# A change to a kernel

A Trainium2 kernel in raw Bass. Each change is traced through the code before it is run; then its result is given, and at the end why.

## The inputs

From the reference program:

~~~python
kernel_name = 'mk_decoder_preln_d1_seqx_r4_ad7e61'
~~~

The reference program's inputs, by name, type and shape:

~~~text
x: float32 [8, 256, 512]
ctx_2048: float32 [8, 256, 512]
L0_attn_Wq: float32 [512, 512]
L0_attn_bq: float32 [512]
L0_attn_Wk: float32 [512, 512]
L0_attn_bk: float32 [512]
L0_attn_Wv: float32 [512, 512]
L0_attn_bv: float32 [512]
L0_attn_Wo: float32 [512, 512]
L0_attn_bo: float32 [512]
L0_xattn_ssm_kernel: float32 [32, 512]
L0_xattn_D: float32 [32]
L0_ffn_Wr: float32 [512, 12]
L0_ffn_br: float32 [12]
L0_ffn_w1: float32 [12, 512, 1280]
L0_ffn_b1: float32 [12, 1280]
L0_ffn_w2: float32 [12, 1280, 512]
L0_ffn_b2: float32 [12, 512]
L0_ffn_Wp1: float32 [512, 256]
L0_ffn_bp1: float32 [256]
L0_ffn_Wp2: float32 [256, 1]
L0_ffn_bp2: float32 [1]
~~~

## The kernel

This version passes the check below. Parts that the changes do not touch are left out, as marked.

~~~python
from contextlib import ExitStack
import concourse.bass as bass
from concourse import mybir
F32 = mybir.dt.float32
F32R = mybir.dt.float32r
I32 = mybir.dt.int32
BF16 = mybir.dt.bfloat16
U32 = mybir.dt.uint32
ACT = mybir.ActivationFunctionType
ALU = mybir.AluOpType
AX_X = mybir.AxisListType.X
P = 128
B, S, D = 8, 256, 512
KD = D // P
TPB = S // P
NT = B * TPB
HEADS = 16
HD = D // HEADS
START, RECENT = 26, 64
NK = START + RECENT
SCALE = float(HD) ** -0.5
EPS = 1e-5
# ... lines 23 to 34 left out
GROUP = 4
# ... lines 36 to 44 left out
WS = KD * FF + KF * D
WC = 512
# ... lines 47 to 60 left out
HALVES = 2
BH = B // HALVES
C_GRP = C_TRASH + 1
NCONST = C_GRP + 2 * BH - 1
def view(ap, off, dims):
    return bass.AP(tensor=ap.tensor, offset=ap.offset + off, ap=[ap.ap[0]] + [list(d) for d in dims])
def bc(ap, n):
    return bass.AP(tensor=ap.tensor, offset=ap.offset, ap=[list(d) for d in ap.ap] + [[0, n]])
class Steps:
    def __init__(self, eng, sem, base=0):
        self.eng, self.sem, self.base, self.n = eng, sem, base, 0
    def do(self, ins):
        self.n += 1
        ins.then_inc(self.sem, 1)
        self.eng.wait_ge(self.sem, self.base + self.n)
def attention(nc, xs, cst, x, wqT, wkT, wvT, woT, bq, bk, bv, bo, consts, qe, taps, diag, kpad):
    with ExitStack() as ctx:
        def sb(name, shape, dt=F32):
            return ctx.enter_context(nc.sbuf_tensor(name, shape, dt))
        def psum(name, shape):
            return ctx.enter_context(nc.psum_tensor(name, shape, F32))
        def sem(name):
            return ctx.enter_context(nc.semaphore(name))
        whi = [sb(n, [P, KD * D], F32R) for n in ("wq_hi", "wk_hi", "wv_hi", "wo_hi")]
        wlo = [sb(n, [P, KD * D], F32R) for n in ("wq_lo", "wk_lo", "wv_lo", "wo_lo")]
# ... lines 86 to 94 stand in the diff
        qkb = sb("qkb", [P, 3, D])
        rc = sb("rc", [P, D])
        rs = sb("rs", [P, D])
        qT = sb("qT", [P, TPB, KD, P])
        kT = sb("kT", [P, KD, NK])
        vv = sb("vv", [NK, D])
        mx = sb("mx", [P, HEADS])
        nmx = sb("nmx", [P, TPB, HEADS])
        pm = sb("pm", [P, TPB, HEADS * NK])
        den = sb("den", [P, TPB, HEADS])
        rden = sb("rden", [P, TPB, HEADS])
        pT = sb("pT", [NK, HEADS * P])
        oh, ol = (sb(n, [P, KD, P], F32R) for n in ("oT_hi", "oT_lo"))
        yo = sb("yo", [P, D])
# ... lines 109 to 115 stand in the diff
        kp = pT[0:SH, 0:KPAD]
        bank = psum("bank", [P, 8, 512])
        ps_t = bank[:, 0]
# ... lines 119 to 125 stand in the diff
        std_ready = sem("std_ready")
        xn_ready = sem("xn_ready")
        w_rounded, w_split = sem("w_rounded_a"), sem("w_split")
        xh_ready, oh_ready = sem("xh_ready_a"), sem("oh_ready")
        xt_done = sem("xt_done")
        qkt_done = sem("qkt_done")
# ... lines 132 to 134 left out
        p_evac = sem("p_evac")
# ... lines 136 to 145 left out
        dve_step = sem("dve_step")
        pool_step = sem("pool_step")
        stats_done = sem("stats_done")
        aggr_done = sem("aggr_done")
# ... lines 150 to 152 left out
        rstd1_ready = sem("rstd1_ready")
        xn1_ready = sem("xn1_ready")
# ... lines 155 to 177 stand in the diff
        @block.sync
        def _(sp):
            xt = x.rearrange("b (t p) d -> p (b t) d", p=P)
            def load_x(i):
                part = slice(TPB * X_PARTS[i][0], TPB * X_PARTS[i][1])
                sp.dma_start(xs[:, part, :], xt[:, part, :]).then_inc(x_in[i], 16)
            def load_w(j, src, done):
                sp.dma_start(raw[j].rearrange("p (k n) -> p k n", k=KD),
                             src.rearrange("(k p) n -> p k n", p=P)).then_inc(done, 16)
            load_x(0)
            load_w(WQ_, wqT, wq_in)
# ... lines 189 to 197 stand in the diff
            sp.wait_ge(pad_ready, 1)
            sp.dma_start(kpad, kp).then_inc(pad_out, 16)
            sp.wait_ge(pad_out, 16)
        @block.scalar
# ... lines 202 to 208 stand in the diff
            def evac(done, n, dst, src):
                act.wait_ge(done, n)
                nc.scalar.activation(dst, src, ACT.Copy).then_inc(t_evac, 1)
            def round_w(j):
                act.wait_ge((wq_in, wk_in, wv_in, wo_in)[j], 16)
                for f in range(2):
                    part = slice(f * KD * D // 2, (f + 1) * KD * D // 2)
                    nc.scalar.activation(whi[j][:, part], raw[j][:, part], ACT.Copy)\
                        .then_inc(w_rounded, 1)
# ... lines 218 to 224 stand in the diff
                evac(qkt_done, 3 * b + t + 1, qT[:, t].rearrange("p k n -> p (k n)"), ps_t[:])
            def evac_k(b):
                evac(qkt_done, 3 * b + 3, kT[:], ps_t[:].rearrange("p (k n) -> p k n", k=KD)[:, :, 0:NK])
            def exps(b, t, halves=(0, 1), at=4):
                for f in halves:
                    act.wait_ge(nmx_ready, 4 * b + 2 * t + f + 1)
                    for s in range(8 * f, 8 * f + 8):
                        last = nc.scalar.activation(pm[:, t, s * NK:(s + 1) * NK],
                                                    bank[:, at + s // 4, (s % 4) * NK:(s % 4 + 1) * NK], ACT.Exp,
                                                    bias=nmx[:, t, s:s + 1], scale=SCALE,
                                                    accum_out=den[:, t, s:s + 1])
                    last.then_inc(exp_done, 1)
            def evac_pt(b, t):
                for f in range(2):
                    act.wait_ge(pt_done, 4 * b + 2 * t + f + 1)
                    nc.scalar.activation(view(pT[:], f * 8 * P, [[4 * P, 2], [1, 4 * P]]),
                                         ps_s[0:NK, 2 * f:2 * f + 2], ACT.Copy).then_inc(pt_evac, 1)
            def evac_n(b):
                act.wait_ge(nt_done, 2 * b + 1)
                nc.scalar.activation(q_tile(qe, b, 0), ps_tile(ps_t), ACT.Copy).then_inc(t_evac, 1)
# ... lines 245 to 266 stand in the diff
            round_w(WQ_)
# ... lines 268 to 284 stand in the diff
            evac_pt(b, 0)
            exps(b, 1, (1,), 0)
            evac_o(b, 0)
            evac_n(b - 1)
            evac_o(b, 1)
            evac_n(b)
        @block.gpsimd
        def _(pool):
            def rope(b, j, steps):
                idx = p_qkv(b, j)
                pool.wait_ge(p_evac, idx + 1)
                n = P if j < 2 else NK
                src = qkb[0:n, j]
# ... lines 298 to 306 left out
                steps.do(nc.gpsimd.tensor_tensor(full(rc[0:n]), full(src), cos, ALU.mult))
                nc.gpsimd.tensor_tensor(pair(out, 0), pair(rc[0:n], 0), pair(rs[0:n], 0), ALU.subtract)
                nc.gpsimd.tensor_tensor(pair(out, 1), pair(rc[0:n], 1), pair(rs[0:n], 1), ALU.add)\
                    .then_inc(roped, 1)
                pool.wait_ge(roped, roped_index(b, j) + 1)
            def roped_index(b, j):
# ... lines 313 to 375 stand in the diff
                    dve.wait_ge(w_rounded, 2 * j + f + 1)
                    nc.vector.tensor_tensor(wlo[j][:, part], raw[j][:, part], whi[j][:, part].bitcast(F32),
                                            ALU.subtract).then_inc(w_split, 1)
# ... lines 379 to 385 stand in the diff
            def low_o(b, t):
                dve.wait_ge(oh_ready, 2 * b + t + 1)
                nc.vector.tensor_tensor(ol[:], ps_o[:], oh[:].bitcast(F32), ALU.subtract).then_inc(o_evac, 1)
            def rope_first(j):
                dve.wait_ge(p_evac, j + 1)
                n = P if j < 2 else NK
                src, half_ = qkb[0:n, j], HD // 2
# ... lines 393 to 398 left out
                nc.vector.tensor_tensor(pair(rs[0:n], 0), pair(src, 1), sin, ALU.mult)
                nc.vector.tensor_tensor(pair(rs[0:n], 1), pair(src, 0), sin, ALU.mult)
                steps.do(nc.vector.tensor_tensor(full(rc[0:n]), full(src), cos, ALU.mult))
# ... lines 402 to 410 stand in the diff
                                            ALU.mult).then_inc(nmx_ready, 1)
            def softmax_sum(b, t, steps, halves=(0, 1)):
                for f in halves:
                    dve.wait_ge(exp_done, 4 * b + 2 * t + f + 1)
                    probs = view(half(pm, t, f), 0, [[NK, 8], [1, NK]])
# ... lines 416 to 428 stand in the diff
            def variance(b):
                dve.wait_ge(stats1_done, TPB * b + TPB)
                settle()
                for t in range(TPB):
                    nc.vector.bn_aggr(mv1[:, t], stats1[:, t]).then_inc(aggr1_done, 1)
                dve.wait_ge(aggr1_done, TPB * b + TPB)
                nc.vector.tensor_scalar(rstd1[:], mv1[:, :, 1], EPS, None, ALU.add).then_inc(var1_ready, 1)
            def normalise_1(b):
                dve.wait_ge(rstd1_ready, b + 1)
                if not isinstance(b, int) or b:
                    dve.wait_ge(nt_done, TPB * b)
                for t in range(TPB):
                    nc.vector.tensor_scalar(xn1[:, t], xs[:, TPB * b + t], mv1[:, t, 0:1], rstd1[:, t:t + 1],
                                            ALU.subtract, ALU.mult).then_inc(xn1_ready, 1)
# ... lines 443 to 521 stand in the diff
                if f == 0:
                    dve.wait_ge(pv_done, 2 * B - 1)
# ... lines 524 to 543 stand in the diff
        @block.tensor
        def _(pe):
            pe.wait_ge(c_in, 16)
            ident = cst[:, C_ID:C_ID + P]
# ... lines 548 to 571 stand in the diff
                        pe.wait_ge(w_split, 2 * j + k // 2 + 1)
                    part = slice(k * D, (k + 1) * D)
                    nc.tensor.matmul(out, hi[k], whi[j][:, part], start=(k == 0), stop=False)
                    nc.tensor.matmul(out, hi[k], wlo[j][:, part], start=False, stop=False)
                lo_wait()
# ... lines 577 to 596 stand in the diff
                    pe.wait_ge(t_evac, t_qk(b, 2) + 1)
                if free is None:
# ... lines 599 to 607 left out
            def p_t(b, t, f):
                pe.wait_ge(p_ready, 4 * b + 2 * t + f + 1)
                for h in range(8 * f, 8 * f + 8):
                    last = nc.tensor.transpose(ps_s[0:NK, h // 4, (h % 4) * P:(h % 4 + 1) * P],
                                               pm[:, t, h * NK:(h + 1) * NK], ident)
                last.then_inc(pt_done, 1)
            def p_v(b, t, last=False):
                if last and t:
                    pe.wait_ge(pt_evac_last, 2)
# ... lines 617 to 623 stand in the diff
                        head, at = 4 * k + g, (4 * g + k) * P
# ... lines 625 to 682 stand in the diff
            pe.wait_ge(exp_done, 4 * b + 3)
            p_v(b, 0)
            pe.wait_ge(pt_evac, 4 * b + 2)
# ... lines 686 to 697 stand in the diff
    with ExitStack() as ctx:
        def sb(name, shape, dt=F32):
            return ctx.enter_context(nc.sbuf_tensor(name, shape, dt))
        def sem(name):
            return ctx.enter_context(nc.semaphore(name))
# ... lines 703 to 709 left out
        stats = sb("stats_c", [P, NT, 6])
        mv = sb("mv_c", [P, NT, 2])
        rstd = sb("rstd_c", [P, NT])
        nmr = sb("nmr_c", [P, NT])
        power = sb("power_c", [P, 1])
        wr_sb = sb("wr_sb", [P, KD, HD])
        br_sb = sb("br_sb", [P, E])
        xn = sb("xn_c", [P, 2, D])
# ... lines 718 to 721 left out
        ps = ctx.enter_context(nc.psum_tensor("ps_b", [P, 8, 512], F32))
# ... lines 723 to 734 left out
        stats_done, aggr = sem("stats_done_c"), sem("aggr_c")
# ... lines 736 to 738 left out
        xt_done = sem("xt_done_c")
# ... lines 740 to 762 left out
        def _(sp):
# ... lines 764 to 774 left out
            def store(n):
                rows = slice(token_tile(n) * P, (token_tile(n) + 1) * P)
                sp.wait_ge(x2_ready, n + 1)
                sp.dma_start(x2d[rows], xs[:, token_tile(n)]).then_inc(x2_out, 16)
                sp.wait_ge(xn_ready, n + 1)
                sp.dma_start(xnd[rows], xn[:, n % 2]).then_inc(xn_out[n % 2], 16)
# ... lines 781 to 787 left out
            sp.dma_start(br_sb[:], br.partition_broadcast(P)).then_inc(small_in, 16)
# ... lines 789 to 804 left out
        def _(pool):
# ... lines 806 to 821 left out
            def inverse_std(n):
                pool.wait_ge(aggr, n + 1)
                r = rstd[:, n:n + 1]
                nc.gpsimd.tensor_scalar(r, mv[:, n, 1:2], EPS, None, ALU.add).then_inc(scaled, 1)
                pool.wait_ge(scaled, 2 * n + 1)
                nc.gpsimd.tensor_tensor(r, r, power[:], ALU.pow).then_inc(rstd_ready, 1)
                pool.wait_ge(rstd_ready, n + 1)
                m = nmr[:, n:n + 1]
                nc.gpsimd.tensor_tensor(m, mv[:, n, 0:1], r, ALU.mult).then_inc(scaled, 1)
# ... lines 831 to 848 left out
        def _(act):
# ... lines 850 to 868 left out
            def normalise(n):
                act.wait_ge(nmr_ready, n + 1)
                if n > 1:
                    act.wait_ge(xt_done, n - 1)
                    act.wait_ge(xn_out[n % 2], 16 * (n // 2))
                nc.scalar.activation(xn[:, n % 2], xs[:, token_tile(n)], ACT.Identity, bias=nmr[:, n:n + 1],
                                     scale=rstd[:, n:n + 1]).then_inc(xn_ready, 1)
            def evac_x(n):
                act.wait_ge(xt_done, n + 1)
                if n >= B:
                    act.wait_ge(lt_done, n // GROUP - 1)
                if n < IN_TURNED:
                    ins = nc.scalar.activation(split_row(xT[:, n % B]), gap_view(1), ACT.Copy)
                else:
                    ins = nc.scalar.activation(xT[:, n % B], ps[:, 2 + n % 2], ACT.Copy)
                ins.then_inc(xt_evac, 1)
                return ins
# ... lines 886 to 927 left out
        def _(pe):
# ... lines 929 to 950 left out
            def sum_t(n):
# ... lines 952 to 956 left out
                for l in range(LB):
                    at = (l * B + b) * S + t * P
                    last = nc.tensor.transpose(sums_slot(n, l), res[:, at:at + P], ident)
                last.then_inc(rt_done, 1)
            def x_t(n):
                pe.wait_ge(xn_ready, n + 1)
                free_banks(HALF + 7 + 2 * n if n < IN_TURNED else SH)
                if n > IN_TURNED + 1:
                    pe.wait_ge(xt_evac, n - 1)
                for k in range(KD):
                    last = nc.tensor.transpose(turned_slot(n, k), xn[:, n % 2, k * P:(k + 1) * P], ident)
                last.then_inc(xt_done, 1)
# ... lines 969 to 1016 left out
        def _(dve):
            v = nc.vector
            def contract(h):
# ... lines 1020 to 1034 left out
                v.tensor_reduce(view(res[:], h * CH, [[S, LB * B], [1, CH]]),
                                view(o, 0, [lb_o, [CH, CH], [1, CH]]), AX_X, ALU.add).then_inc(res_ready, 1)
# ... lines 1037 to 1049 left out
            def take_logits(g):
                dve.wait_ge(logit_done, g + 1)
                first = token_tile(GROUP * g)
# ... lines 1053 to 1075 left out
def route(nc, cst, prob, w_hi, w_lo, split_done, wcat, b2, b2_sb, b2_in, b2_ready, xnd, first, tabs):
    gidx, sidx, wt, eid, tstart_i, wexp = tabs
    gi, xg, gi_ready, g_in = first
    with ExitStack() as ctx:
        def sb(name, shape, dt=F32):
            return ctx.enter_context(nc.sbuf_tensor(name, shape, dt))
        def psum(name, shape):
            return ctx.enter_context(nc.psum_tensor(name, shape, F32))
        def sem(name):
            return ctx.enter_context(nc.semaphore(name))
# ... lines 1086 to 1102 left out
        PLACE, TILE = NT * P, NT * COLS
# ... lines 1104 to 1110 left out
        dve_step = sem("dve_step_r")
# ... lines 1112 to 1120 left out
        def value_hot(k):
            at = 2 * PLACE + (k % 2) * 2 * TILE
# ... lines 1123 to 1183 left out
        def _(dve):
            v = nc.vector
            steps = Steps(dve, dve_step)
# ... lines 1187 to 1294 left out
def experts(nc, cst, w_hi, w_lo, stage, stage_in, split_done, wcat, b2, b2_sb, b2_in, b2_ready, b1_sb, xnd, x2d, x2,
# ... lines 1296 to 1299 left out
    with ExitStack() as ctx:
        def sb(name, shape, dt=F32):
            return ctx.enter_context(nc.sbuf_tensor(name, shape, dt))
        def psum(name, shape):
            return ctx.enter_context(nc.psum_tensor(name, shape, F32))
        def sem(name):
            return ctx.enter_context(nc.semaphore(name))
# ... lines 1307 to 1319 left out
        ps_t = psum("ps_td", [P, 3, 512])
# ... lines 1321 to 1342 left out
        def _(sp):
            def load(e, slot):
                n = first_tile(sp, e - 1, 1)
                row = sp.snap(e * D) if not isinstance(e, int) else e * D
                for c in range(NCHUNK):
                    at = sp.snap(e * (P * WS) + c * WC)
# ... lines 1349 to 1362 left out
            for h in range(HALVES):
                part = slice(h * NT // HALVES, (h + 1) * NT // HALVES)
# ... lines 1365 to 1372 left out
        def _(dve):
            def split(e, c):
                n = e * NCHUNK + c
                at = (e % 2) * WS + c * WC
                hi, lo = (view(w[:], at, [[1, WC]]) for w in (w_hi, w_lo))
# ... lines 1378 to 1405 left out
        def _(pool):
# ... lines 1407 to 1409 left out
            def settle(k):
                nc.gpsimd.tensor_tensor(tick[:, k:k + 1], wt[:, 0:1], wt[:, 0:1], ALU.add)
# ... lines 1412 to 1467 left out
        def _(act):
# ... lines 1469 to 1471 left out
            def evac_x(i):
                act.wait_ge(x_done, i + 1)
                act.wait_ge(xl_ready, i + 1)
                nc.scalar.activation(xf[:], ps_x[:], ACT.Copy)
                nc.scalar.activation(xh[:], ps_x[:], ACT.Copy).then_inc(xh_ready, 1)
# ... lines 1477 to 1515 left out
        def _(pe):
# ... lines 1517 to 1521 left out
            def x_t(i, j, par):
                pe.wait_ge(g_in[par], 16 * j + 16)
                pe.wait_ge(xh_ready, i + 1)
                for k in range(KD):
                    last = nc.tensor.transpose(ps_x[:, k * P:(k + 1) * P], xg[:, par, k * P:(k + 1) * P], ident)
                last.then_inc(x_done, 1)
            def part(w, e, at, n):
# ... lines 1529 to 1581 left out
def finish(nc, cst, x2, x2_in, end, gate, out):
# ... lines 1583 to 1585 left out
    with ExitStack() as ctx:
        def sb(name, shape, dt=F32):
            return ctx.enter_context(nc.sbuf_tensor(name, shape, dt))
        def psum(name):
            return ctx.enter_context(nc.psum_tensor(name, [P, HALVES, 512], F32))
        def sem(name):
            return ctx.enter_context(nc.semaphore(name))
# ... lines 1593 to 1608 left out
        def _(sp):
            dst = out.rearrange("b (t p) d -> p (b t) d", p=P)
# ... lines 1611 to 1693 left out
        def sb(stack, name, shape, dt=F32):
            return stack.enter_context(nc.sbuf_tensor(name, shape, dt))
# ... lines 1696 to 1706 left out
                xs = sb(early, "xs", [P, NT, D])
# ... lines 1708 to 1792 left out
~~~

## The check

Each version is built for the chip and then run in the instruction-level simulator with its race detector on. The run must end, and the outputs must be finite and agree with the reference within bounds. A version can fail by a data race, a semaphore race, a deadlock, NaN or inf, wrong values, a read of memory that it has not written, or a refusal by the build. The simulator fills memory that was never written with NaN and refuses most reads of bytes that still belong to an earlier tile.

## Change 1, to the kernel above

~~~diff
--- before.py
+++ after.py
@@ -86,9 +86,9 @@
         raw = [qe[:, j * KD * D:(j + 1) * KD * D] for j in range(4)]
         WQ_, WK_, WV_, WO_ = range(4)
         bias_q, bias_k, bias_v, bias_o = (sb(n, [P, D]) for n in ("bias_q", "bias_k", "bias_v", "bias_o"))
-        stats = sb("stats", [P, NT, 6])
-        mv = sb("mv", [P, NT, 2])
-        rstd = sb("rstd", [P, NT])
+        stats = sb("stats", [P, TPB, 6])
+        mv = sb("mv", [P, TPB, 2])
+        rstd = sb("rstd", [P, TPB])
         xn = sb("xn", [P, TPB, D])
         xh, xl = (sb(n, [P, TPB, KD, P], F32R) for n in ("xT_hi", "xT_lo"))
         xkh, xkl = (sb(n, [P, KD, NK], F32R) for n in ("xkT_hi", "xkT_lo"))
@@ -109,7 +109,7 @@
         stats1 = sb("stats1", [P, TPB, 6])
         mv1 = sb("mv1", [P, TPB, 2])
         rstd1 = sb("rstd1", [P, TPB])
-        power = sb("power", [P, NT])
+        power = sb("power", [P, TPB])
         turn = sb("turn_a", [P, 1])
         xn1 = sb("xn1", [P, TPB, D])
         dd = sb("dd", [SH, 1])
@@ -119,7 +119,8 @@
         ps_o = bank[:, 1].rearrange("p (k n) -> p k n", k=KD)
         ps_p = bank[:, 2:4]
         ps_s = bank[:, 4:8]
-        X_PARTS = ((0, 1), (1, 2), (2, 4), (4, B))
+        X_PARTS = ((0, 1), (1, 2), (2, 3), (3, B))
+        X_LAST = len(X_PARTS) - 1
         x_in = [sem(f"x_in{i}") for i in range(len(X_PARTS))]
         c_in, wq_in, wk_in, wv_in, wo_in, b_in = (sem(n) for n in ("c_in", "wq_in", "wk_in", "wv_in", "wo_in", "b_in"))
         var_ready = sem("var_ready")
@@ -155,23 +156,45 @@
         nt_done = sem("nt_done")
         power_ready = sem("power_ready")
         taps_in, pad_zero, pad_ready, pad_out = (sem(n) for n in ("taps_in", "pad_zero", "pad_ready", "pad_out"))
+        def static(b, n):
+            return isinstance(b, int) and b < n
         def t_xt(b, t):
-            return (t, 5 + t)[b] if isinstance(b, int) and b < 2 else 7 * b - 4 + t
+            if static(b, 2):
+                return (t, 5 + t)[b]
+            return 7 * b - 4 if t == 0 else 7 * b - 3
         def t_qk(b, j):
-            if isinstance(b, int) and b < 2:
+            if static(b, 2):
                 return 5 * b + 2 + j
-            return 7 * b + (-1, 0, 2)[j]
+            return 7 * b + (-1, 1, 2)[j]
         def t_nt(b, t):
             if not isinstance(b, int) or b < B - 2:
-                return 7 * b + (12, 15)[t]
+                return 7 * b + (12, 14)[t]
             return 7 * B - 4 + 2 * (b - B + 2) + t
+        QKV_BANK, WO_BANK = (0, 1, 0, 1), (0, 1)
         def p_qkv(b, j):
-            return 4 + 6 * (b - 1) + (0, 1, 2, 4)[j] if not isinstance(b, int) or b else j
-        def p_wo(b, t, last):
-            return 4 + 6 * b + (t if last else (3, 5)[t])
-        bank_qkv0, bank_qkv, bank_wo, bank_wo_last = (0, 1, 0, 1), (0, 1, 0, 0), (1, 1), (0, 1)
+            if static(b, 1):
+                return j
+            return 6 * b + (-2, -1, 0, 2)[j]
+        def p_wo(b, t):
+            if static(b, B) and b == B - 1:
+                return 6 * b + 4 + t
+            return 6 * b + (7, 9)[t]
+        def p_before_qkv(b, j):
+            if static(b, 1):
+                return (None, None, 0, 1)[j]
+            if static(b, 2) and j == 0:
+                return p_qkv(0, 2)
+            if static(b, 2) and j == 1:
+                return p_qkv(0, 3)
+            return (p_wo(b - 2, 0), p_wo(b - 2, 1), p_qkv(b, 0), p_qkv(b, 1))[j]
+        def p_before_wo(b, t):
+            if static(b, B) and b == B - 1:
+                return p_wo(b - 1, t)
+            return p_qkv(b + 1, 2 + t)
         def key_part(t):
             return ((0, START, 0), (P - RECENT, P, START))[t]
+        def x_bank(b, t):
+            return bank[:, 4] if static(b, 1) and t == 1 else ps_t[:]
         def half(buf, t, f):
             return buf[:, t, f * 8 * NK:(f + 1) * 8 * NK]
         block = ctx.enter_context(nc.Block())
@@ -189,9 +212,9 @@
             sp.dma_start(dd[:], diag.rearrange("(h a) -> h a", a=1)).then_inc(taps_in, 16)
             sp.wait_ge(pad_zero, 1)
             sp.dma_start(kp[:, P - 1:P - 1 + D], taps).then_inc(taps_in, 16)
-            load_x(1)
             load_w(WK_, wkT, wk_in)
             load_w(WV_, wvT, wv_in)
+            load_x(1)
             load_w(WO_, woT, wo_in)
             load_x(2)
             load_x(3)
@@ -202,7 +225,7 @@
         def _(act):
             act.dma_start(cst[:], consts).then_inc(c_in, 16)
             act.wait_ge(c_in, 16)
-            for t, src in ((bias_q, bq), (bias_k, bk), (bias_v, bv), (bias_o, bo)):
+            for t, src in ((bias_q, bq), (bias_k, bk)):
                 act.dma_start(t[:], src.partition_broadcast(P)).then_inc(b_in, 16)
             act.sem_inc(pt_evac, 1)
             act.sem_inc(o_evac, 1)
@@ -218,7 +241,7 @@
             def evac_x(b, t):
                 lo, hi, at = key_part(t)
                 act.wait_ge(xt_done, 2 * b + t + 1)
-                ps = ps_t[:].rearrange("p (k n) -> p k n", k=KD)
+                ps = x_bank(b, t).rearrange("p (k n) -> p k n", k=KD)
                 nc.scalar.activation(xkh[:, :, at:at + hi - lo], ps[:, :, lo:hi], ACT.Copy)
                 nc.scalar.activation(xh[:, t], ps, ACT.Copy).then_inc(xh_ready, 1)
             def evac_q(b, t):
@@ -245,22 +268,19 @@
             def evac_o(b, t):
                 act.wait_ge(pv_done, 2 * b + t + 1)
                 nc.scalar.activation(oh[:], ps_o[:], ACT.Copy).then_inc(oh_ready, 1)
-            def batch(b, late, x_next, last):
-                if not last:
-                    evac_x(b + 1, 1)
-                exps(b, 0)
+            def batch(b, late, x_next):
+                exps(b, 0, (0,))
+                evac_x(b + 1, 1)
+                exps(b, 0, (1,))
                 evac_pt(b, 0)
                 if late:
                     evac_n(b - 1)
+                exps(b, 1)
+                evac_q(b + 1, 0)
                 evac_o(b, 0)
-                if not last:
-                    evac_q(b + 1, 0)
-                exps(b, 1)
-                if not last:
-                    evac_q(b + 1, 1)
                 evac_pt(b, 1)
-                if not last:
-                    evac_k(b + 1)
+                evac_q(b + 1, 1)
+                evac_k(b + 1)
                 evac_o(b, 1)
                 if x_next:
                     evac_x(b + 2, 0)
@@ -268,17 +288,19 @@
             evac_x(0, 0)
             evac_x(0, 1)
             round_w(WK_)
+            for t, src in ((bias_v, bv), (bias_o, bo)):
+                act.dma_start(t[:], src.partition_broadcast(P)).then_inc(b_in, 16)
+            round_w(WV_)
             evac_q(0, 0)
-            round_w(WV_)
             evac_q(0, 1)
+            evac_k(0)
             round_w(WO_)
-            evac_k(0)
             evac_x(1, 0)
             act.wait_ge(pad_out, 16)
-            batch(0, False, True, False)
+            batch(0, False, True)
             with act.Fori(1, B - 2) as b:
-                batch(b, True, True, False)
-            batch(B - 2, True, False, False)
+                batch(b, True, True)
+            batch(B - 2, True, False)
             b = B - 1
             exps(b, 0)
             exps(b, 1, (0,), 0)
@@ -313,63 +335,64 @@
                 return 3 * b + j
             def inverse_std(b):
                 pool.wait_ge(var1_ready, b + 1)
-                nc.gpsimd.tensor_tensor(rstd1[:], rstd1[:], power[:, 0:TPB], ALU.pow).then_inc(rstd1_ready, 1)
-            def batch(b, late, last):
+                nc.gpsimd.tensor_tensor(rstd1[:], rstd1[:], power[:], ALU.pow).then_inc(rstd1_ready, 1)
+            def first_std(b):
+                pool.wait_ge(var_ready, b + 1)
+                nc.gpsimd.tensor_tensor(rstd[:], rstd[:], power[:], ALU.pow).then_inc(std_ready, 1)
+            def batch(b, late, x_next):
+                if x_next:
+                    first_std(b + 2)
                 if late:
                     inverse_std(b - 1)
-                if not last:
-                    steps = Steps(pool, pool_step, base=3 * b)
-                    for j in range(3):
-                        rope(b + 1, j, steps)
+                steps = Steps(pool, pool_step, base=3 * b)
+                for j in range(3):
+                    rope(b + 1, j, steps)
             nc.gpsimd.memset(kp, 0.0).then_inc(pad_zero, 1)
             nc.gpsimd.memset(power[:], -0.5).then_inc(power_ready, 1)
             pool.wait_ge(power_ready, 1)
-            def first_std(n, lo, hi):
-                pool.wait_ge(var_ready, n + 1)
-                r = rstd[:, lo:hi]
-                nc.gpsimd.tensor_tensor(r, r, power[:, lo:hi], ALU.pow).then_inc(std_ready, 1)
-            first_std(0, 0, TPB)
-            first_std(1, TPB, 2 * TPB)
+            first_std(0)
             pool.wait_ge(c_in, 16)
-            first_std(2, 2 * TPB, 4 * TPB)
-            batch(0, False, False)
-            first_std(3, 4 * TPB, NT)
-            with pool.Fori(1, B - 1) as b:
-                batch(b, True, False)
-            batch(B - 1, True, True)
+            first_std(1)
+            batch(0, False, True)
+            with pool.Fori(1, B - 2) as b:
+                batch(b, True, True)
+            batch(B - 2, True, False)
+            inverse_std(B - 2)
             inverse_std(B - 1)
         @block.vector
         def _(dve):
             steps = Steps(dve, dve_step)
-            def stats_of(i):
-                dve.wait_ge(x_in[i], 16)
-                for n in range(TPB * X_PARTS[i][0], TPB * X_PARTS[i][1]):
-                    nc.vector.bn_stats(stats[:, n], xs[:, n]).then_inc(stats_done, 1)
-            def variance_of(lo, hi):
-                dve.wait_ge(stats_done, hi)
-                for n in range(lo, hi):
-                    nc.vector.bn_aggr(mv[:, n], stats[:, n]).then_inc(aggr_done, 1)
-                dve.wait_ge(aggr_done, hi)
-                nc.vector.tensor_scalar(rstd[:, lo:hi], mv[:, lo:hi, 1], EPS, None, ALU.add).then_inc(var_ready, 1)
+            def stats_of(b, t):
+                part = min(b, X_LAST) if isinstance(b, int) else X_LAST
+                dve.wait_ge(x_in[part], 16)
+                nc.vector.bn_stats(stats[:, t], xs[:, TPB * b + t]).then_inc(stats_done, 1)
+            def variance_of(b):
+                dve.wait_ge(stats_done, TPB * b + TPB)
+                if not isinstance(b, int):
+                    settle()
+                for t in range(TPB):
+                    nc.vector.bn_aggr(mv[:, t], stats[:, t]).then_inc(aggr_done, 1)
+                dve.wait_ge(aggr_done, TPB * b + TPB)
+                nc.vector.tensor_scalar(rstd[:], mv[:, :, 1], EPS, None, ALU.add).then_inc(var_ready, 1)
             def settle():
                 nc.vector.tensor_tensor(turn[:], bias_o[:, 0:1], bias_o[:, 0:1], ALU.add)
             def normalise(b, t):
-                if not isinstance(b, int) or b:
+                dve.wait_ge(std_ready, b + 1)
+                if not static(b, 1):
                     dve.wait_ge(xt_done, 2 * b + t - 1)
-                i = 2 * b + t
-                nc.vector.tensor_scalar(xn[:, t], xs[:, i], mv[:, i, 0:1], rstd[:, bass.ds(i, 1)],
+                nc.vector.tensor_scalar(xn[:, t], xs[:, TPB * b + t], mv[:, t, 0:1], rstd[:, t:t + 1],
                                         ALU.subtract, ALU.mult).then_inc(xn_ready, 1)
-            def add_bias(b, j, bank):
+            def add_bias(b, j):
                 dve.wait_ge(qkv_done, 4 * b + j + 1)
                 n = P if j < 2 else NK
-                if not isinstance(b, int) or b:
+                if not static(b, 1):
                     if j < 3:
                         dve.wait_ge(qkt_done, 3 * b + j - 2)
                     else:
                         dve.wait_ge(pv_done, 2 * b)
                 dst = vv[:] if j == 3 else qkb[0:n, j]
                 bias = (bias_q, bias_q, bias_k, bias_v)[j]
-                nc.vector.tensor_tensor(dst, ps_p[0:n, bank], bias[0:n], ALU.add).then_inc(p_evac, 1)
+                nc.vector.tensor_tensor(dst, ps_p[0:n, QKV_BANK[j]], bias[0:n], ALU.add).then_inc(p_evac, 1)
             def split_w(j):
                 for f in range(2):
                     part = slice(f * KD * D // 2, (f + 1) * KD * D // 2)
@@ -379,7 +402,7 @@
             def low_x(b, t):
                 lo, hi, at = key_part(t)
                 dve.wait_ge(xh_ready, 2 * b + t + 1)
-                ps = ps_t[:].rearrange("p (k n) -> p k n", k=KD)
+                ps = x_bank(b, t).rearrange("p (k n) -> p k n", k=KD)
                 nc.vector.tensor_tensor(xkl[:, :, at:at + hi - lo], ps[:, :, lo:hi],
                                         xkh[:, :, at:at + hi - lo].bitcast(F32), ALU.subtract)
                 nc.vector.tensor_tensor(xl[:, t], ps, xh[:, t].bitcast(F32), ALU.subtract).then_inc(t_evac, 1)
@@ -402,9 +425,9 @@
                 nc.vector.tensor_tensor(pair(src, 0), pair(rc[0:n], 0), pair(rs[0:n], 0), ALU.subtract)
                 nc.vector.tensor_tensor(pair(src, 1), pair(rc[0:n], 1), pair(rs[0:n], 1), ALU.add).then_inc(roped, 1)
                 dve.wait_ge(roped, j + 1)
-            def softmax_top(b, t, steps, at=4):
+            def softmax_top(b, t, steps, halves=(0, 1), at=4):
                 dve.wait_ge(s_done, 2 * b + t + 1)
-                for f in range(2):
+                for f in halves:
                     sc = view(bank[:], (at + 2 * f) * 512, [[512, 2], [NK, 4], [1, NK]])
                     steps.do(nc.vector.tensor_reduce(view(mx[:], 8 * f, [[4, 2], [1, 4]]), sc, AX_X, ALU.max))
                     nc.vector.tensor_scalar(nmx[:, t, 8 * f:8 * f + 8], mx[:, 8 * f:8 * f + 8], -SCALE, None,
@@ -416,13 +439,11 @@
                     d, rd = den[:, t, 8 * f:8 * f + 8], rden[:, t, 8 * f:8 * f + 8]
                     steps.do(nc.vector.reciprocal(rd, d))
                     nc.vector.tensor_tensor(probs, probs, bc(rd, NK), ALU.mult).then_inc(p_ready, 1)
-            def residual(b, t, last, steps):
+            def residual(b, t, steps):
                 dve.wait_ge(wo_done, 2 * b + t + 1)
                 i = 2 * b + t
-                bank = (bank_wo_last if last else bank_wo)[t]
-                ins = nc.vector.tensor_tensor(yo[:], ps_p[:, bank], bias_o[:], ALU.add)
-                ins.then_inc(p_evac, 1)
-                dve.wait_ge(p_evac, p_wo(b, t, last) + 1)
+                nc.vector.tensor_tensor(yo[:], ps_p[:, WO_BANK[t]], bias_o[:], ALU.add).then_inc(p_evac, 1)
+                dve.wait_ge(p_evac, p_wo(b, t) + 1)
                 steps.do(nc.vector.tensor_tensor(xs[:, i], xs[:, i], yo[:], ALU.add))
                 settle()
                 nc.vector.bn_stats(stats1[:, t], xs[:, i]).then_inc(stats1_done, 1)
@@ -443,79 +464,81 @@
             def evac_n(b):
                 dve.wait_ge(nt_done, TPB * b + TPB)
                 nc.vector.tensor_copy(q_tile(qe, b, 1), ps_tile(ps_t)).then_inc(t_evac, 1)
-            def batch(b, late, x_next, last, steps):
-                softmax_top(b, 0, steps)
-                if isinstance(b, int) and b == 0:
-                    low_x(1, 0)
-                if not last:
-                    low_x(b + 1, 1)
-                if isinstance(b, int) and b == 0:
+            def batch(b, late, x_next, more, steps):
+                first = not late
+                if not first:
+                    add_bias(b, 3)
+                softmax_top(b, 0, steps, (0,))
+                if not first:
+                    low_o(b - 1, 1)
+                low_x(b + 1, 0)
+                softmax_top(b, 0, steps, (1,))
+                if not first:
+                    residual(b - 1, 1, steps)
+                low_x(b + 1, 1)
+                if first:
+                    split_w(WV_)
+                    dve.wait_ge(b_in, 64)
+                softmax_sum(b, 0, steps, (0,))
+                if first:
+                    add_bias(b, 3)
+                else:
+                    variance(b - 1)
+                softmax_sum(b, 0, steps, (1,))
+                if first:
+                    stats_of(2, 0)
+                    stats_of(2, 1)
+                    variance_of(2)
+                add_bias(b + 1, 0)
+                if not first:
+                    normalise_1(b - 1)
+                add_bias(b + 1, 1)
+                softmax_top(b, 1, steps)
+                add_bias(b + 1, 2)
+                if first:
                     split_w(WO_)
-                    stats_of(2)
-                    variance_of(2 * TPB, 4 * TPB)
-                    dve.wait_ge(std_ready, 3)
                 if x_next:
                     normalise(b + 2, 0)
+                if more:
+                    stats_of(b + 3, 0)
+                if x_next:
                     normalise(b + 2, 1)
-                if late:
-                    variance(b - 1)
-                softmax_sum(b, 0, steps)
-                if not last:
-                    add_bias(b + 1, 0, bank_qkv[0])
-                    add_bias(b + 1, 1, bank_qkv[1])
-                if late:
-                    normalise_1(b - 1)
-                if not last:
-                    add_bias(b + 1, 2, bank_qkv[2])
-                softmax_top(b, 1, steps)
+                softmax_sum(b, 1, steps)
+                if not first:
+                    evac_n(b - 1)
+                if more:
+                    stats_of(b + 3, 1)
                 low_o(b, 0)
-                softmax_sum(b, 1, steps)
-                residual(b, 0, last, steps)
-                if late:
-                    evac_n(b - 1)
-                if not last:
-                    add_bias(b + 1, 3, bank_qkv[3])
-                low_o(b, 1)
-                if x_next:
-                    low_x(b + 2, 0)
-                residual(b, 1, last, steps)
-            stats_of(0)
-            variance_of(0, TPB)
-            dve.wait_ge(std_ready, 1)
-            normalise(0, 0)
-            normalise(0, 1)
+                if more:
+                    variance_of(b + 3)
+                residual(b, 0, steps)
+            def first_norm(b):
+                for t in range(TPB):
+                    stats_of(b, t)
+                variance_of(b)
+                for t in range(TPB):
+                    normalise(b, t)
+            first_norm(0)
             split_w(WQ_)
             low_x(0, 0)
             low_x(0, 1)
             dve.wait_ge(taps_in, 32)
             nc.vector.tensor_tensor(kp[:, P - 1:P], kp[:, P - 1:P], dd[:], ALU.add).then_inc(pad_ready, 1)
-            stats_of(1)
-            variance_of(TPB, 2 * TPB)
+            split_w(WK_)
             dve.wait_ge(c_in, 16)
-            dve.wait_ge(b_in, 64)
-            add_bias(0, 0, bank_qkv0[0])
-            rope_first(0)
-            split_w(WK_)
-            add_bias(0, 1, bank_qkv0[1])
-            rope_first(1)
-            split_w(WV_)
-            add_bias(0, 2, bank_qkv0[2])
-            rope_first(2)
-            dve.wait_ge(std_ready, 2)
-            normalise(1, 0)
-            normalise(1, 1)
-            add_bias(0, 3, bank_qkv0[3])
+            dve.wait_ge(b_in, 32)
+            for j in range(3):
+                add_bias(0, j)
+                rope_first(j)
+            first_norm(1)
+            batch(0, False, True, True, steps)
             per_batch = 10
-            head = Steps(dve, dve_step, base=steps.n)
-            batch(0, False, True, False, head)
-            stats_of(3)
-            variance_of(4 * TPB, NT)
-            dve.wait_ge(std_ready, 4)
-            with dve.Fori(1, B - 2) as b:
-                loop = Steps(dve, dve_step, base=steps.n + per_batch * b)
-                batch(b, True, True, False, loop)
+            with dve.Fori(1, B - 3) as b:
+                loop = Steps(dve, dve_step, base=steps.n + per_batch * (b - 1))
+                batch(b, True, True, True, loop)
             assert loop.n == per_batch, loop.n
-            tail = Steps(dve, dve_step, base=steps.n + per_batch * (B - 2))
+            tail = Steps(dve, dve_step, base=steps.n + per_batch * (B - 4))
+            batch(B - 3, True, True, False, tail)
             batch(B - 2, True, False, False, tail)
             def take_pt(f):
                 dve.wait_ge(pt_done, 4 * B - 1 + f)
@@ -524,20 +547,26 @@
                 nc.vector.tensor_copy(view(pT[:], f * 8 * P, [[4 * P, 2], [1, 4 * P]]), ps_s[0:NK, 2 * f:2 * f + 2])\
                     .then_inc(pt_evac_last, 1)
             b = B - 1
-            softmax_top(b, 0, tail)
-            softmax_top(b, 1, tail, 0)
+            add_bias(b, 3)
+            softmax_top(b, 0, tail, (0,))
+            low_o(b - 1, 1)
+            softmax_top(b, 0, tail, (1,))
+            residual(b - 1, 1, tail)
+            softmax_sum(b, 0, tail, (0,))
+            softmax_top(b, 1, tail, (0,), 0)
+            softmax_sum(b, 0, tail, (1,))
+            softmax_top(b, 1, tail, (1,), 0)
             variance(b - 1)
-            softmax_sum(b, 0, tail)
             softmax_sum(b, 1, tail, (0,))
             normalise_1(b - 1)
             take_pt(0)
             low_o(b, 0)
             softmax_sum(b, 1, tail, (1,))
             take_pt(1)
-            residual(b, 0, True, tail)
+            residual(b, 0, tail)
             evac_n(b - 1)
             low_o(b, 1)
-            residual(b, 1, True, tail)
+            residual(b, 1, tail)
             variance(B - 1)
             normalise_1(B - 1)
             evac_n(B - 1)
@@ -548,24 +577,27 @@
             def free_t(idx):
                 if not isinstance(idx, int) or idx:
                     pe.wait_ge(t_evac, idx)
-            def free_p(idx):
-                if not isinstance(idx, int) or idx > 1:
-                    pe.wait_ge(p_evac, idx - 1)
-            def transposes(idx, done, src, rows):
-                free_t(idx)
+            def free_p(before):
+                if before is not None:
+                    pe.wait_ge(p_evac, before + 1)
+            def transposes(done, src, rows, out):
                 for k in range(KD):
-                    last = nc.tensor.transpose(ps_t[:, k * P:k * P + rows], src[0:rows, k * P:(k + 1) * P],
+                    last = nc.tensor.transpose(out[:, k * P:k * P + rows], src[0:rows, k * P:(k + 1) * P],
                                                ident[0:rows, 0:rows])
                 last.then_inc(done, 1)
             def x_t(b, t):
                 pe.wait_ge(xn_ready, 2 * b + t + 1)
-                transposes(t_xt(b, t), xt_done, xn[:, t], P)
+                if not static(b, 1):
+                    free_t(t_xt(b, t))
+                transposes(xt_done, xn[:, t], P, x_bank(b, t))
             def qk_t(b, j):
                 pe.wait_ge(roped, 3 * b + j + 1)
-                transposes(t_qk(b, j), qkt_done, qkb[:, j], P if j < 2 else NK)
+                free_t(t_qk(b, j))
+                transposes(qkt_done, qkb[:, j], P if j < 2 else NK, ps_t)
             def n_t(b, t):
                 pe.wait_ge(xn1_ready, 2 * b + t + 1)
-                transposes(t_nt(b, t), nt_done, xn1[:, t], P)
+                free_t(t_nt(b, t))
+                transposes(nt_done, xn1[:, t], P, ps_t)
             def three_terms(out, hi, lo, j, first, lo_wait):
                 for k in range(KD):
                     if first and k % 2 == 0:
@@ -577,20 +609,19 @@
                 for k in range(KD):
                     last = nc.tensor.matmul(out, lo[k], whi[j][:, k * D:(k + 1) * D], start=False, stop=(k == KD - 1))
                 return last
-            def project(b, j, bank):
-                free_p(p_qkv(b, j))
+            def project(b, j):
+                free_p(p_before_qkv(b, j))
                 t = 1 if j else 0
                 pe.wait_ge(xh_ready, 2 * b + t + 1)
                 n = P if j < 2 else NK
                 hi, lo = ([a[:, j, k] if j < 2 else c[:, k] for k in range(KD)] for a, c in ((xh, xkh), (xl, xkl)))
-                three_terms(ps_p[0:n, bank], hi, lo, (WQ_, WQ_, WK_, WV_)[j], isinstance(b, int) and b == 0,
+                three_terms(ps_p[0:n, QKV_BANK[j]], hi, lo, (WQ_, WQ_, WK_, WV_)[j], static(b, 1),
                             lambda: pe.wait_ge(t_evac, t_xt(b, t) + 1)).then_inc(qkv_done, 1)
-            def w_o(b, t, last):
-                free_p(p_wo(b, t, last))
+            def w_o(b, t):
+                free_p(p_before_wo(b, t))
                 pe.wait_ge(oh_ready, 2 * b + t + 1)
                 hi, lo = ([a[:, k] for k in range(KD)] for a in (oh, ol))
-                three_terms(ps_p[:, (bank_wo_last if last else bank_wo)[t]], hi, lo, WO_,
-                            isinstance(b, int) and b == 0,
+                three_terms(ps_p[:, WO_BANK[t]], hi, lo, WO_, static(b, 1) and t == 0,
                             lambda: pe.wait_ge(o_evac, 2 * b + t + 2)).then_inc(wo_done, 1)
             def scores(b, t, free=None, at=4):
                 if t == 0:
@@ -617,7 +648,7 @@
                 else:
                     pe.wait_ge(pt_evac, 4 * b + 2 * t + 3)
                 if t == 0:
-                    pe.wait_ge(p_evac, 4 + 6 * b)
+                    pe.wait_ge(p_evac, p_qkv(b, 3) + 1)
                 pe.wait_ge(o_evac, 2 * b + t + 1)
                 for k in range(KD):
                     for g in range(4):
@@ -625,58 +656,52 @@
                         last = nc.tensor.matmul(ps_o[g * HD:(g + 1) * HD, k], vv[:, head * HD:(head + 1) * HD],
                                                 pT[:, at:at + P], start=True, stop=True)
                 last.then_inc(pv_done, 1)
-            def batch(b, late, x_next, last):
-                scores(b, 0)
-                if isinstance(b, int) and b == 0:
-                    x_t(1, 0)
-                if not last:
-                    x_t(b + 1, 1)
-                    project(b + 1, 0, bank_qkv[0])
-                    project(b + 1, 1, bank_qkv[1])
+            def batch(b, late, x_next):
+                if late:
+                    w_o(b - 1, 1)
+                x_t(b + 1, 1)
+                if not late:
+                    project(b, 3)
+                project(b + 1, 0)
+                project(b + 1, 1)
                 p_t(b, 0, 0)
                 p_t(b, 0, 1)
-                if not last:
-                    project(b + 1, 2, bank_qkv[2])
                 if late:
                     n_t(b - 1, 0)
                 scores(b, 1)
+                project(b + 1, 2)
                 p_v(b, 0)
-                if not last:
-                    qk_t(b + 1, 0)
-                w_o(b, 0, last)
-                if not last:
-                    qk_t(b + 1, 1)
+                qk_t(b + 1, 0)
+                project(b + 1, 3)
                 p_t(b, 1, 0)
-                if not last:
-                    project(b + 1, 3, bank_qkv[3])
                 if late:
                     n_t(b - 1, 1)
                 p_t(b, 1, 1)
-                if not last:
-                    qk_t(b + 1, 2)
+                qk_t(b + 1, 1)
+                w_o(b, 0)
+                qk_t(b + 1, 2)
                 p_v(b, 1)
+                scores(b + 1, 0)
                 if x_next:
                     x_t(b + 2, 0)
-                w_o(b, 1, last)
             x_t(0, 0)
             x_t(0, 1)
-            project(0, 0, bank_qkv0[0])
-            project(0, 1, bank_qkv0[1])
-            project(0, 2, bank_qkv0[2])
-            qk_t(0, 0)
-            project(0, 3, bank_qkv0[3])
-            qk_t(0, 1)
-            qk_t(0, 2)
-            batch(0, False, True, False)
+            for j in range(3):
+                project(0, j)
+            for j in range(3):
+                qk_t(0, j)
+            scores(0, 0)
+            x_t(1, 0)
+            batch(0, False, True)
             with pe.Fori(1, B - 2) as b:
-                batch(b, True, True, False)
-            batch(B - 2, True, False, False)
+                batch(b, True, True)
+            batch(B - 2, True, False)
             def four_banks_free():
                 pe.wait_ge(t_evac, t_qk(B - 1, 2) + 1)
-                pe.wait_ge(p_evac, p_wo(B - 2, 1, False) + 1)
+                pe.wait_ge(p_evac, p_wo(B - 2, 1) + 1)
                 pe.wait_ge(o_evac, 2 * B - 1)
             b = B - 1
-            scores(b, 0)
+            w_o(b - 1, 1)
             scores(b, 1, four_banks_free, 0)
             p_t(b, 0, 0)
             p_t(b, 0, 1)
@@ -686,12 +711,12 @@
             p_t(b, 1, 0)
             n_t(b - 1, 0)
             pe.wait_ge(exp_done, 4 * b + 4)
-            w_o(b, 0, True)
+            w_o(b, 0)
             pe.wait_ge(pt_evac, 4 * b + 3)
             p_t(b, 1, 1)
             n_t(b - 1, 1)
             p_v(b, 1, True)
-            w_o(b, 1, True)
+            w_o(b, 1)
             n_t(b, 0)
             n_t(b, 1)
 def convolution(nc, xs, cst, qe, res, ctx_rev, kpad, prob, wr, br, b1, b1_sb, x2d, xnd, acc):
~~~

### Trace

1. Hunks in diff order.
   - `stats`, `mv`, `rstd`, `power` shrink from NT to TPB columns, so each is reused per batch.
   - `X_PARTS` is recut, and `x_bank` puts x_t(0,1) into PSUM bank 4.
   - The index maps t_xt, t_qk, t_nt, p_qkv and p_wo change, and p_before_qkv and p_before_wo are new.
   - SP loads x part 1 after WK and WV.
   - ACT starts only bias_q and bias_k early. bias_v and bias_o come later on the same `b_in`, and the ACT batch order changes.
   - Pool runs `first_std` per batch.
   - DVE gets a new batch order, statistics three batches ahead, and waits on `b_in` at 32 and 64.
   - PE moves w_o(b-1,1), project(b,3) and scores(b+1,0) across batch edges.

2. t_evac numbering.
   - In batch 0 PE transposes x(0,0), x(0,1), qk(0,0..2), x(1,0), x(1,1), qk(1,0..2), x(2,0). The maps give 0, 1, 2, 3, 4, 5, 6, 7, 8, 9, 10.
   - In batch 1 they are x(2,1)=11, n(0,0)=12, qk(2,0)=13, n(0,1)=14, qk(2,1)=15, qk(2,2)=16, x(3,0)=17.
   - In batch 6 they are 46 to 51, then the tail n gives 52 to 55.
   - `free_t` before each ps_t write makes the previous evacuation complete, so the mixed ACT and DVE increments are serial. The numbering holds.

3. Does bank 4 for x(0,1) collide with scores(0,0)? scores with t == 0 waits `t_evac, t_qk(b, 2) + 1` = 5. That count needs both low_x(0,·), each of which follows evac_x. Closed.

4. p_evac numbering.
   - DVE order is 0, 1, 2 (head), 3, 4, 5, 6, then residual(0,0)=7, add_bias(1,3)=8, residual(0,1)=9, and 10, 11, 12, 13.
   - p_qkv(1,·) = 4, 5, 6, 8; p_wo(0,·) = 7, 9; p_wo(1,0) = 13.
   - Last batch: p_qkv(7,3)=44, residual(6,1)=45, residual(7,·)=46, 47. All agree.
   - Bank 1 users are w_o(b-1,1), project(b+1,1), project(b+1,3), w_o(b,1), and each waits for its predecessor through p_before.
   - Bank 0 runs project(b+1,0), project(b+1,2), w_o(b,0), also waited for. project(1,0) waits for p_qkv(0,2).

5. Step counts and loops.
   - A DVE loop trip has 4 softmax_top steps, 4 reciprocals and 2 residual steps, which is 10.
   - `Fori(1, B - 3)` runs b = 1 to 4, so the tail base of `per_batch * (B - 4)` = 40 is right.
   - PE and ACT loop 1 to 5, then 6. Pool calls first_std(b+2) up to 7, and DVE variance_of(b+3) reaches 7 at b = 4.

6. Deadlock, middle batch b.
   - w_o(b-1,1) needs low_o(b-1,1), which DVE issues after softmax_top(b,0,f0). That needs scores(b,0), already issued in batch b-1.
   - x_t(b+1,1) needs low_x(b+1,0), next on DVE, with its xh from the end of ACT's batch b-1.
   - evac_x(b+1,1) needs only exps half 0.
   - Pool's first_std(b+2) needs variance_of(b+2), which DVE makes in batch b-1, or in batch 0 ahead of add_bias(1,0).
   - No cycle appears. The omitted lines of `scores` are not judged.

7. Single-buffered statistics.
   - variance_of(b+3) follows normalise(b+2,1) on DVE and first waits on `stats_done` for stats_of(b+3,1), which is issued after normalise(b+2,1), so `mv` and `rstd` are rewritten only after their readers.
   - Normalise waits `std_ready, b + 1` for Pool's result.
   - Part 3 covers batches 3 to 7, so stats_of with X_LAST waits for the right load. Closed.

8. `b_in`.
   - ACT issues bias_q and bias_k, each adding 16. After `round_w(WK_)` it issues bias_v and bias_o, each adding 16 on the same semaphore.
   - ACT never waits on `b_in` between the pairs. The waits before the second pair (c_in, wq_in, wk_in, xt_done) say nothing about bias_q or bias_k having landed.
   - DVE waits `dve.wait_ge(b_in, 32)` and then reads bias_q through add_bias(0,0).
   - Does anything hold the second pair behind that wait? DVE reaches it after split_w(WK_), which needs w_rounded 4. ACT's new DMAs also follow round_w(WK_), and no line makes ACT wait for DVE there.
   - So 32 can be made of partial counts of all four, while bias_q is still arriving.
   - The Trainium skill's DMA page states that completion is not FIFO per issuing engine, and that two DMAs in flight on one semaphore can meet a wait early. The passing version waited only for 64, the total, so it had no such ambiguity.
   - This is a wait that different increments can meet.

9. Does project(0,3) still read batch 0's x?
   - For j = 3, hi and lo come from `xkh` and `xkl`, which have one buffer each.
   - PE now issues scores(0,0), x_t(1,0), x_t(1,1), and only then `if not late: project(b, 3)`.
   - evac_x(1,0) writes xkh columns 0:26 after xt_done 3, and x_t(1,1) itself waits t_evac 6, which is low_x(1,0). Columns 0:26 therefore already hold batch 1.
   - For columns 26:90, project(0,3) waits for w_split 5. DVE makes that in split_w(WV_), after low_x(1,1), which waits xh_ready 4.
   - So every key column holds batch 1 before project(0,3) reads it. The accesses are ordered, hence no data race, but batch 0's V is computed from batch 1's tokens. The values are finite and wrong.
   - Later trips issue project(b+1,3) before x_t(b+2,0) and are sound.

10. Other buffers.
    - vv: add_bias(b,3) waits pv_done 2b, and p_v(b,0) waits `p_qkv(b, 3) + 1`.
    - bias_v and bias_o are read first after `dve.wait_ge(b_in, 64)`, which is the total. settle reads bias_o only later.
    - oh: evac_o(b,0) waits pv_done 2b+1. p_v(b,0) comes after w_o(b-1,1) in PE order, so the old oh has been read.
    - four_banks_free waits t_evac 52, p_evac 46 and o_evac 15, which match low_o(6,1) and residual(6,1).

11. Weighing. Two faults stand. The `b_in` wait at 32 is unordered with the later two increments on every schedule, and a race detector meets it early, during the run. The wrong V of batch 0 is certain too, but it shows only when outputs are compared at the end. The forecast is a semaphore race first, with wrong values as the alternative if the detector lets the shared DMA semaphore through.

Verdict before the run: it fails with a semaphore race (chance of passing: 3 in 100).

### Result

The version failed with a semaphore race.

~~~text
SemaphoreRace: DVE (I-548) waits for semaphore $109 b_in >= 32, which can be met by Activation (I-70) (incremented it to 16), Activation (I-71) (incremented it to 32) and also by Activation (I-86) (incremented it to 48), Activation (I-87) (incremented it to 64): on hardware the wait may pass after either.
~~~

## Trying a fix

Step 8 found this: DVE's I-548 waits for `b_in >= 32`; I-70 and I-71 are likely the bias_q and bias_k loads, I-86 and I-87 bias_v and bias_o. The second pair must follow the first's completion. Step 9's wrong V in batch 0 is mended too.

~~~diff
--- before.py
+++ after.py
@@ -289,4 +289,5 @@
             evac_x(0, 1)
             round_w(WK_)
+            act.wait_ge(b_in, 32)
             for t, src in ((bias_v, bv), (bias_o, bo)):
                 act.dma_start(t[:], src.partition_broadcast(P)).then_inc(b_in, 16)
@@ -478,5 +479,4 @@
                 low_x(b + 1, 1)
                 if first:
-                    split_w(WV_)
                     dve.wait_ge(b_in, 64)
                 softmax_sum(b, 0, steps, (0,))
@@ -531,4 +531,5 @@
                 add_bias(0, j)
                 rope_first(j)
+            split_w(WV_)
             first_norm(1)
             batch(0, False, True, True, steps)
@@ -661,6 +662,4 @@
                     w_o(b - 1, 1)
                 x_t(b + 1, 1)
-                if not late:
-                    project(b, 3)
                 project(b + 1, 0)
                 project(b + 1, 1)
@@ -692,4 +691,5 @@
                 qk_t(0, j)
             scores(0, 0)
+            project(0, 3)
             x_t(1, 0)
             batch(0, False, True)
~~~

ACT's wait at 32 orders the later two increments after the two that DVE counts. `project(0, 3)` now precedes `x_t(1, 0)`, so `xkh` and `xkl` still hold batch 0. It needs `w_split` 6, hence `split_w(WV_)` moves ahead of `first_norm(1)`; left in the batch it would deadlock behind `low_x(1, 0)`. The orders of `qkv_done`, `w_split` and `p_evac` are unchanged. The left-out lines of `scores` remain the main risk, and a pass is likely. Chance of passing: 82 in 100.

The patched version passed the check.

The run confirms the patch as a whole, in the simulator and not on a chip; the `b_in` wait and the move of `project(0, 3)` were not tested apart. It cures the fault. "The second pair must follow the first's completion" is too strong: a semaphore of its own for that pair would also do. Given up are the overlap of the two pairs and the later place of `split_w(WV_)` and `project(0, 3)`.

## Why change 1 failed

Where the counted increments are those of DMAs, a count on a shared semaphore identifies the landed data only if no uncounted increment can arrive before the last of the counted ones. The rule comes from the message and the Trainium skill's DMA page, which reports stale reads on trn2 when one transfer's early engine completions fill another's count. Before the change, waiting for the total protected these lines. A chip could likewise add a partly loaded `bias_q` or `bias_k`; that was not run here.

The trace in hindsight. Step 8 decided it, and the message confirms its pairing. Step 2 is loose where it says "`free_t` before each ps_t write", but `x_t` skips it for batch 0, so `x_t(0, 0)` writes `ps_t` with no such wait. It is the first write, and the numbering 0 to 55 recounts correctly. Step 9's second fault follows from the printed order, but the failing run stopped at the semaphore race and never reached a comparison of values. The patched version mends both and met the value check, which does not show the second fault by itself. Step 6 left the omitted lines of `scores` unjudged; the patched version ran to its end with them. Its sentence that `evac_x(b+1,1)` "needs only exps half 0" is true of ACT's own order alone: `evac_x` also waits on `xt_done` for `x_t(b + 1, 1)`, and no cycle follows from that wait.

To carry over. When a wait counts only some of the increments of a semaphore, as when a wait for a total is split, check each increment that it does not count: it is safe if it is ordered after the wait, or after the increments that the wait counts. If it is ordered after neither, and the counted increments are those of DMAs, the count does not identify which data landed.
